# A change to a kernel

A Trainium2 kernel in Tile for eight cores. Each change is traced through the code before it is run; then its result is given, and at the end why.

## The inputs

From the reference program:

~~~python
kernel_name = 'mk_conv_seq_d1_conv_nchw256_3f3193'
~~~

The reference program's inputs, by name, type and shape, before any split over the cores:

~~~text
x: bfloat16 [32, 256, 28, 28]
L0_conv_w_conv1: bfloat16 [256, 256, 4, 3]
L0_conv_w_center: bfloat16 [256, 256, 1, 1]
L0_conv_b_center: bfloat16 [256]
L0_conv_gamma: bfloat16 [256]
L0_conv_beta: bfloat16 [256]
~~~

## The kernel

This version passes the check below.

~~~python
import ml_dtypes
import numpy as np
from concourse import mybir, bass
from concourse.libnrt import PhysicalAddress
from concourse.replica_groups import get_dma_mask_from_physical, logical_to_physical_core_id
BF = mybir.dt.bfloat16
F32 = mybir.dt.float32
ALU = mybir.AluOpType
ACTF = mybir.ActivationFunctionType
ENG = mybir.EngineType
EPS = 1e-5
NI = 4
HW = 784
def input_shard_spec():
    return {"x": (("core_a", "core_b", "hbm"), None, None, None)}
TAPS = [(-1, 1.0), (1, 1.0), (2, 1.0), (4, 1.0), (5, 1.0), (0, 1 / 2), (3, 1 / 2),
        (7, 1 / 11), (10, 1 / 11), (8, 1 / 11), (11, 1 / 11), (6, 1 / 14), (9, 1 / 14)]
VALID = [(0, 28, 0, 28), (0, 27, 0, 28), (0, 27, 1, 28), (1, 28, 0, 28), (1, 28, 0, 27),
         (0, 28, 0, 27), (0, 28, 1, 28),
         (0, 26, 0, 28), (2, 28, 0, 28), (0, 27, 2, 28), (1, 28, 0, 26), (0, 28, 0, 26), (0, 28, 2, 28)]
SHIFT = [(0, 0), (1, 0), (1, -1), (-1, 0), (-1, 1)]
WBATCH = [(0, 1), (1, 5), (5, 7), (7, 11), (11, 13)]
ORDER = [0, 1, 2, 3, 4, 5, 6, 7, 8, 9, 10, 11, 12]
GROUPS = [(0, 128, 1), (128, 64, 2), (192, 32, 4), (224, 32, 4)]
def kernel(tc, ins, outs):
    nc = tc.nc
    x = ins["x"].rearrange("i c h w -> c i (h w)")
    w1 = ins["L0_conv_w_conv1"]
    wc = ins["L0_conv_w_center"]
    out = outs[0].rearrange("i c h w -> i c (h w)")
    ident_np = np.eye(128, dtype=np.float32)
    sel_np = np.zeros((128, 3, 128), np.float32)
    p = np.arange(128)
    for k, (m, wgt) in enumerate([(128, 1 / 8), (64, 1 / 16), (32, 1 / 32)]):
        sel_np[:, k, :] = ((p[:, None] % m) == (p[None, :] % m)) * wgt
    ident_d = nc.inline_tensor(ident_np.astype(ml_dtypes.bfloat16))
    sel_d = nc.inline_tensor(sel_np.reshape(128, 384))
    with (
        tc.sbuf_pool(name="sb", bufs=1) as pool,
        tc.sbuf_pool(name="rot", bufs=2) as rot,
        tc.psum_pool(name="ps", bufs=1) as pp,
        tc.tile_pool(name="dr", bufs=1, space=bass.MemoryType.DRAM) as dpool,
    ):
        xc = [pool.tile([128, 2, HW], BF, name=f"xc{i}") for i in range(NI)]
        xp = [pool.tile([128, 2, 30, 32], BF, name=f"xp{i}") for i in range(2)]
        v2 = [pool.tile([128, 2, 29, 28], BF, name=f"v2_{i}") for i in range(NI)]
        S = [[pool.tile([128, 2, VALID[t][1] - VALID[t][0], VALID[t][3] - VALID[t][2]], BF, name=f"s{t}_{i}")
              for i in range(NI)] for t in range(7, 13)]
        h2 = pool.tile([128, 2, 36, 32], BF, name="h2")
        h3 = pool.tile([128, 2, 36, 30], BF, name="h3")
        h5s = [pool.tile([128, 2, 36, 28], BF, name=f"h5_{k}") for k in range(2)]
        b32s = [pool.tile([128, 2, 33, 30], BF, name=f"b32_{k}") for k in range(2)]
        b33 = pool.tile([128, 2, 30, 30], BF, name="b33")
        b34 = pool.tile([128, 2, 31, 30], BF, name="b34")
        wraw = [[pool.tile([128, 128, 12], BF, name=f"wraw{ct}", tag=f"wraw{ct}") for ct in range(2)] for o in range(2)]
        wcr = pool.tile([128, 2, 256], BF, name="wcr")
        wt = [[pool.tile([128, 2 * (b - a), 128], BF, name=f"wt{o}_{a}") for (a, b) in WBATCH] for o in range(2)]
        ident = pool.tile([128, 128], BF, name="ident")
        sel = pool.tile([128, 3, 128], F32, name="sel")
        warm = pool.tile([128, 512], BF, name="warm")
        ones8 = pool.tile([8, 1], F32, name="ones8")
        eps_t = pool.tile([128, 1], F32, name="eps_t")
        convA = pool.tile([128, NI, HW], BF, name="convA")
        prm = pool.tile([3, 256], BF, name="prm")
        prmx = pool.tile([3, 4, 128], BF, name="prmx")
        par = pool.tile([128, 4, 3], F32, name="par")
        ys = [pool.tile([128, n, HW], BF, name=f"y{g}") for g, n in enumerate((4, 2, 1, 1))]
        res = [None] + [pool.tile([128, n, HW], BF, name=f"res{g}") for g, n in ((1, 2), (2, 1), (3, 1))]
        rs = [pool.tile([8, 256], F32, name=f"rs{g}") for g in range(4)]
        recv = [dpool.tile([8, 128, 4 // GROUPS[g][2], HW], BF, name=f"recv{g}") for g in range(4)]
        nc.sync.dma_start(out=xc[0][:], in_=x[:, 0, :].rearrange("(k p) f -> p k f", p=128))
        nc.scalar.dma_start(out=ident[:], in_=nc_const(nc, ident_d))
        nc.scalar.dma_start(out=wcr[:], in_=wc.rearrange("(o p) c h w -> p o (c h w)", p=128))
        w1r = w1.rearrange("o c h w -> o c (h w)")
        for ct in range(2):
            nc.sync.dma_start(out=wraw[0][ct][:], in_=w1r[0:128, ct * 128:ct * 128 + 128, :])
        for i in range(1, NI):
            nc.sync.dma_start(out=xc[i][:], in_=x[:, i, :].rearrange("(k p) f -> p k f", p=128))
        for ct in range(2):
            nc.sync.dma_start(out=wraw[1][ct][:], in_=w1r[128:256, ct * 128:ct * 128 + 128, :])
        nc.scalar.dma_start(out=sel[:].rearrange("p a b -> p (a b)"), in_=nc_const(nc, sel_d))
        for k, nm in enumerate(("gamma", "beta", "b_center")):
            nc.scalar.dma_start(out=prm[k:k + 1, :], in_=ins["L0_conv_" + nm].rearrange("(a c) -> a c", a=1))
        for pr in range(2):
            nc.scalar.dma_start(out=res[1][:, pr, :], in_=ins["x"][2 * pr:2 * pr + 2, 128:192].rearrange("i c h w -> i c (h w)"))
        for g in (2, 3):
            c0 = GROUPS[g][0]
            nc.scalar.dma_start(out=res[g][:, 0, :], in_=ins["x"][:, c0:c0 + 32].rearrange("i c h w -> i c (h w)"))
        nc.vector.memset(xp[0][:], 0.0)
        for t, n in ((h2, 36), (h3, 36)):
            nc.gpsimd.memset(t[:, :, 0:4, :], 0.0)
            nc.gpsimd.memset(t[:, :, 32:36, :], 0.0)
        for k in range(2):
            nc.gpsimd.memset(b32s[k][:, :, 0:2, :], 0.0)
            nc.gpsimd.memset(b32s[k][:, :, 31:33, :], 0.0)
            nc.gpsimd.memset(h5s[k][:, :, 0:4, :], 0.0)
            nc.gpsimd.memset(h5s[k][:, :, 32:36, :], 0.0)
        nc.vector.memset(warm[:], 0.0)
        nc.vector.memset(xp[1][:], 0.0)
        nc.vector.memset(ones8[:], 1.0)
        nc.vector.memset(eps_t[:], EPS)
        def prep_weights(o):
            for bi, (a, b) in enumerate(WBATCH):
                pt = pp.tile([128, 1024], BF, name="wps", tag="conv", bufs=7)
                n = 0
                for t in range(a, b):
                    for ct in range(2):
                        bn = TAPS[t][0]
                        src = wcr[:, o, ct * 128:ct * 128 + 128] if bn < 0 else wraw[o][ct][:, :, bn]
                        nc.tensor.transpose(pt[:, n * 128:n * 128 + 128], src, ident[:])
                        n += 1
                nc.scalar.activation(wt[o][bi][:].rearrange("p a b -> p (a b)"), pt[:, 0:n * 128], ACTF.Copy, scale=TAPS[a][1])
        def wblk(o, t, ct, c0, n):
            for bi, (a, b) in enumerate(WBATCH):
                if a <= t < b:
                    return wt[o][bi][:, 2 * (t - a) + ct, c0:c0 + n]
        def add(o_, a_, b_):
            nc.vector.tensor_tensor(o_, a_, b_, ALU.add)
        def pad_image(i):
            X = xp[i % 2][:, :, 1:29, 2:30]
            src = xc[i][:].rearrange("p k (r c) -> p k r c", c=28)
            if i == 0:
                nc.vector.tensor_copy(X, src)
            else:
                nc.scalar.activation(X, src, ACTF.Copy)
        def pair_rows(i):
            src = xc[i][:].rearrange("p k (r c) -> p k r c", c=28)
            nc.gpsimd.tensor_tensor(v2[i][:, :, 1:28, :], src[:, :, 0:27, :], src[:, :, 1:28, :], ALU.add)
            nc.gpsimd.tensor_copy(v2[i][:, :, 0:29:28, :], src[:, :, 0:28:27, :])
        def pool_image(i):
            X = xp[i % 2]
            b32, h5 = b32s[i % 2], h5s[i % 2]
            gadd = lambda o_, a_, b_: nc.gpsimd.tensor_tensor(o_, a_, b_, ALU.add)
            add(h2[:, :, 4:32, 0:31], X[:, :, 1:29, 0:31], X[:, :, 1:29, 1:32])
            add(h3[:, :, 4:32, :], h2[:, :, 4:32, 0:30], X[:, :, 1:29, 2:32])
            add(b32[:, :, 2:31, :], h3[:, :, 3:32, :], h3[:, :, 4:33, :])
            add(h5[:, :, 4:32, :], h2[:, :, 4:32, 0:28], h3[:, :, 4:32, 2:30])
            gadd(S[0][i][:], b32[:, :, 5:31, 1:29], h5[:, :, 8:34, 0:28])
            gadd(S[1][i][:], b32[:, :, 2:28, 1:29], h5[:, :, 2:28, 0:28])
            add(b33[:], b32[:, :, 1:31, :], h3[:, :, 4:34, :])
            add(b34[:], b32[:, :, 0:31, :], b32[:, :, 2:33, :])
            add(S[2][i][:], b33[:, :, 3:30, 0:26], h2[:, :, 8:35, 0:26])
            add(S[3][i][:], b33[:, :, 0:27, 4:30], h2[:, :, 1:28, 5:31])
            add(S[4][i][:], b34[:, :, 3:31, 4:30], h2[:, :, 8:36, 5:31])
            add(S[5][i][:], b34[:, :, 0:28, 0:26], h2[:, :, 0:28, 0:26])
        def moving(t, ct, i, r0, r1):
            a, b, c0, c1 = VALID[t]
            if t < 5:
                dy, dx = SHIFT[t]
                return xc[i][:, ct].rearrange("p (r c) -> p r c", c=28)[:, r0 + dy:r1 + dy, c0 + dx:c1 + dx]
            if t == 5:
                return v2[i][:, ct, r0 + 1:r1 + 1, c0 + 1:c1 + 1]
            if t == 6:
                return v2[i][:, ct, r0:r1, c0 - 1:c1 - 1]
            return S[t - 7][i][:, ct, r0 - a:r1 - a, :]
        def new_tile():
            return pp.tile([128, 512], F32, name="cps", tag="conv", bufs=7)
        def conv_taps(ps, g, imgs, h, taps):
            c0, n, par_imgs = GROUPS[g]
            for t in taps:
                a, b, x0, x1 = VALID[t]
                r0, r1 = max(a, 14 * h), min(b, 14 * h + 14)
                for ct in range(2):
                    for j, i in enumerate(imgs):
                        o_ = ps[j * n:(j + 1) * n, 0:392].rearrange("p (r c) -> p r c", c=28)[:, r0 - 14 * h:r1 - 14 * h, x0:x1]
                        kw = {} if n == 128 else dict(tile_position=(0, j * n))
                        nc.tensor.matmul(o_, lhsT=wblk(c0 // 128, t, ct, c0 % 128, n), rhs=moving(t, ct, i, r0, r1),
                                         start=(t == 0 and ct == 0), stop=(t == ORDER[-1] and ct == 1), **kw)
        groups = [list(range(8))]
        with tc.manual_schedule(engines={ENG.PE, ENG.DVE, ENG.Activation, ENG.Pool}), tc.collective(replica_groups=groups, shared_outs=[r[:] for r in rs] + [r[:] for r in recv], sems=8) as cc:
            def send_stats(g, st):
                mv = pool.tile([128, 2], F32, name=f"mv{g}")
                nc.vector.bn_aggr(mv[:], st[:].rearrange("p a b -> p (a b)"))
                nc.vector.scalar_tensor_tensor(mv[:, 1:2], mv[:, 0:1], mv[:, 0:1], mv[:, 1:2], ALU.mult, ALU.add)
                pr = pp.tile([128, 512], F32, name="sps", tag="stat", bufs=1)
                k = min(g, 2)
                for q in range(2):
                    nc.tensor.matmul(pr[0:1, q * 128:q * 128 + 128], lhsT=mv[:, q:q + 1], rhs=sel[:, k, :], start=True, stop=True)
                row = pool.tile([1, 256], F32, name=f"row{g}")
                nc.scalar.activation(row[:], pr[0:1, 0:256], ACTF.Copy)
                inc = cc.remote_dma_broadcast_einops(rs[g][:], row[:], remote_sem=cc.sems[g], repeat="R p f -> S (R p) f")
                cc.wait_inc(cc.sems[g], inc, acquire=[rs[g][:]])
            def coefficients(g):
                pt = pp.tile([128, 512], F32, name="sps2", tag="stat", bufs=1)
                for q in range(2):
                    nc.tensor.matmul(pt[:, q:q + 1], lhsT=rs[g][:, q * 128:q * 128 + 128], rhs=ones8[:], start=True, stop=True)
                tot = pool.tile([128, 8], F32, name=f"tot{g}")
                nc.vector.tensor_copy(tot[:, 0:2], pt[:, 0:2])
                m, e2, nv, sd, a, nm, sh = (tot[:, q:q + 1] for q in range(7))
                nc.vector.scalar_tensor_tensor(nv, m, m, e2, ALU.mult, ALU.subtract)
                nc.vector.tensor_scalar(nv, nv, 0.0, -1.0, ALU.min, ALU.mult)
                nc.scalar.activation(sd, nv, ACTF.Sqrt, bias=eps_t[:])
                nc.vector.tensor_tensor(nm, m, par[:, g, 2:3], ALU.add)
                nc.vector.tensor_tensor(nm, par[:, g, 2:3], nm, ALU.subtract)
                nc.vector.reciprocal(sd, sd)
                nc.vector.tensor_tensor(a, sd, par[:, g, 0:1], ALU.mult)
                nc.vector.scalar_tensor_tensor(sh, nm, a, par[:, g, 1:2], ALU.mult, ALU.add)
                return a, sh
            def epilogue(g, a, sh, k, src, resid):
                z = rot.tile([128, 392], F32, name="z", bufs=3)
                nc.vector.scalar_tensor_tensor(z[:], src, a, resid, ALU.mult, ALU.add)
                dst = ys[g][:].rearrange("p i f -> p (i f)")[:, k * 392:(k + 1) * 392]
                nc.scalar.activation(dst, z[:], ACTF.Relu, bias=sh)
            def deliver(g):
                c0, n, par_imgs = GROUPS[g]
                nj = 4 // par_imgs
                for arm in tc.SwitchCoreId([ENG.Pool, ENG.SP], n=128):
                    r = arm.logical % 8
                    if r == 0:
                        cc.wait_entry_barrier(synchronizes=[])
                        if par_imgs == 1:
                            nc.sync.dma_start(out=out[0:4, c0:c0 + n, :].rearrange("i c f -> c i f"), in_=ys[g][:])
                        else:
                            for q in range(nj):
                                nc.sync.dma_start(out=out[par_imgs * q:par_imgs * (q + 1), c0:c0 + n, :], in_=ys[g][:, q, :])
                        tot = 0
                        for s in range(1, 8):
                            sp = arm.logical + s
                            m = get_dma_mask_from_physical(logical_to_physical_core_id(sp), arm.pa.phys)
                            tot += bin(m).count("1")
                        cc.wait_inc(cc.sems[4 + g], tot, acquire=[recv[g][:]])
                        for q in range(nj):
                            for i in range(par_imgs):
                                k = q * par_imgs + i
                                nc.sync.dma_start(
                                    out=out[4 + k:32:4, c0:c0 + n, :].rearrange("s c f -> c s f"),
                                    in_=recv[g][1:8, i * n:(i + 1) * n, q, :].rearrange("s c f -> c s f"))
                    else:
                        dst = PhysicalAddress.from_phys(logical_to_physical_core_id(arm.logical - r))
                        m = get_dma_mask_from_physical(arm.pa.phys, dst.phys)
                        o_ = recv[g][r]
                        cc.remote_dma(o_, ys[g][:], remote_sem=cc.sems[4 + g], pid=dst.pnc, routing_id=dst.rid, dma_engine_mask=m)
            wps = pp.tile([128, 512], F32, name="wps0", tag="stat", bufs=1)
            for _ in range(10):
                nc.tensor.matmul(wps[:], lhsT=warm[:, 0:128], rhs=warm[:], start=True, stop=True)
            pad_image(0)
            prep_weights(0)
            pad_image(1)
            for i in range(NI):
                pair_rows(i)
            pool_image(0)
            L0, L1 = ORDER[:7], ORDER[7:]
            A = {}
            for i, h in ((0, 0), (0, 1), (1, 0), (1, 1)):
                A[i, h] = new_tile()
                conv_taps(A[i, h], 0, [i], h, L0)
            prep_weights(1)
            for i, h in ((2, 0), (2, 1), (3, 0)):
                A[i, h] = new_tile()
                conv_taps(A[i, h], 0, [i], h, L0)
            pad_image(2)
            pool_image(1)
            pad_image(3)
            pool_image(2)
            for g, (c0, n, reps) in enumerate(GROUPS):
                for j in range(reps):
                    nc.scalar.activation(prmx[:, g, j * n:(j + 1) * n], prm[:, c0:c0 + n], ACTF.Copy)
            ppar = pp.tile([128, 512], F32, name="ppar", tag="stat", bufs=1)
            for g in range(4):
                nc.tensor.matmul(ppar[:, 3 * g:3 * g + 3], lhsT=prmx[:, g, :], rhs=ident[0:3, 0:3], start=True, stop=True)
            nc.scalar.activation(par[:].rearrange("p a b -> p (a b)"), ppar[:, 0:12], ACTF.Copy)
            def finish_A(i, h):
                conv_taps(A[i, h], 0, [i], h, L1)
                nc.scalar.activation(convA[:, i, 392 * h:392 * h + 392], A[i, h][:, 0:392], ACTF.Copy)
            finish_A(0, 0)
            finish_A(0, 1)
            A[3, 1] = new_tile()
            conv_taps(A[3, 1], 0, [3], 1, L0)
            finish_A(1, 0)
            finish_A(1, 1)
            pool_image(3)
            stA = pool.tile([128, 8, 6], F32, name="stA")
            for i in (2, 3):
                for h in range(2):
                    finish_A(i, h)
            for i in range(NI):
                for h in range(2):
                    nc.vector.bn_stats(stA[:, 2 * i + h, :], convA[:, i, 392 * h:392 * h + 392])
            def close(g):
                a, sh = coefficients(g)
                for k, src in enumerate(srcs[g]):
                    if g == 0:
                        i, h = k // 2, k % 2
                        resid = xc[i][:, 0, 392 * h:392 * h + 392]
                    else:
                        resid = res[g][:].rearrange("p i f -> p (i f)")[:, k * 392:(k + 1) * 392]
                    epilogue(g, a, sh, k, src, resid)
                deliver(g)
            srcs = {0: [convA[:, i, 392 * h:392 * h + 392] for i in range(NI) for h in range(2)]}
            stats = {0: stA}
            for g in range(1, 4):
                c0, n, par_imgs = GROUPS[g]
                nj = 4 // par_imgs
                srcs[g] = []
                stats[g] = pool.tile([128, 2 * nj, 6], F32, name=f"st{g}")
                for k in range(2 * nj):
                    q, h = k // 2, k % 2
                    imgs = list(range(q * par_imgs, (q + 1) * par_imgs))
                    ps = new_tile()
                    if k == 0:
                        conv_taps(ps, g, imgs, h, ORDER[:4])
                        send_stats(g - 1, stats[g - 1])
                        conv_taps(ps, g, imgs, h, ORDER[4:])
                    elif k == 1:
                        conv_taps(ps, g, imgs, h, ORDER[:8])
                        close(g - 1)
                        conv_taps(ps, g, imgs, h, ORDER[8:])
                    else:
                        conv_taps(ps, g, imgs, h, ORDER)
                    nc.vector.bn_stats(stats[g][:, k, :], ps[:, 0:392])
                    srcs[g].append(ps[:, 0:392])
            send_stats(3, stats[3])
            close(3)
def nc_const(nc, t):
    return t[:, :]
~~~

## The check

Each version is built for the chip and then run in the instruction-level simulator with its race detector on. The run must end, and the outputs must be finite and agree with the reference within bounds. A version can fail by a data race, a semaphore race, a deadlock, NaN or inf, wrong values, a read of memory that it has not written, or a refusal by the build. The simulator fills memory that was never written with NaN and refuses most reads of bytes that still belong to an earlier tile. Tile gives a tile its slot at its first write; tiles of one tag take their slots in the order in which the code first writes them, while other ready work may be reordered; a deadlock over slots is found when the kernel is built.

## Change 1, to the kernel above

~~~diff
--- before.py
+++ after.py
@@ -42,16 +42,15 @@
         tc.tile_pool(name="dr", bufs=1, space=bass.MemoryType.DRAM) as dpool,
     ):
         xc = [pool.tile([128, 2, HW], BF, name=f"xc{i}") for i in range(NI)]
-        xp = [pool.tile([128, 2, 30, 32], BF, name=f"xp{i}") for i in range(2)]
         v2 = [pool.tile([128, 2, 29, 28], BF, name=f"v2_{i}") for i in range(NI)]
         S = [[pool.tile([128, 2, VALID[t][1] - VALID[t][0], VALID[t][3] - VALID[t][2]], BF, name=f"s{t}_{i}")
-              for i in range(NI)] for t in range(7, 13)]
-        h2 = pool.tile([128, 2, 36, 32], BF, name="h2")
-        h3 = pool.tile([128, 2, 36, 30], BF, name="h3")
-        h5s = [pool.tile([128, 2, 36, 28], BF, name=f"h5_{k}") for k in range(2)]
-        b32s = [pool.tile([128, 2, 33, 30], BF, name=f"b32_{k}") for k in range(2)]
-        b33 = pool.tile([128, 2, 30, 30], BF, name="b33")
-        b34 = pool.tile([128, 2, 31, 30], BF, name="b34")
+              for i in range(NI)] for t in (7, 9, 11)]
+        b32 = [pool.tile([128, 2, 33, 32], BF, name=f"b32_{i}") for i in range(NI)]
+        b33 = [pool.tile([128, 2, 30, 32], BF, name=f"b33_{i}") for i in range(NI)]
+        b34 = [pool.tile([128, 2, 31, 32], BF, name=f"b34_{i}") for i in range(NI)]
+        h2s = [pool.tile([128, 2, 36, 32], BF, name=f"h2_{k}") for k in range(2)]
+        h5s = [pool.tile([128, 2, 36, 32], BF, name=f"h5_{k}") for k in range(2)]
+        h3 = pool.tile([128, 2, 36, 32], BF, name="h3")
         wraw = [[pool.tile([128, 128, 12], BF, name=f"wraw{ct}", tag=f"wraw{ct}") for ct in range(2)] for o in range(2)]
         wcr = pool.tile([128, 2, 256], BF, name="wcr")
         wt = [[pool.tile([128, 2 * (b - a), 128], BF, name=f"wt{o}_{a}") for (a, b) in WBATCH] for o in range(2)]
@@ -68,37 +67,46 @@
         res = [None] + [pool.tile([128, n, HW], BF, name=f"res{g}") for g, n in ((1, 2), (2, 1), (3, 1))]
         rs = [pool.tile([8, 256], F32, name=f"rs{g}") for g in range(4)]
         recv = [dpool.tile([8, 128, 4 // GROUPS[g][2], HW], BF, name=f"recv{g}") for g in range(4)]
-        nc.sync.dma_start(out=xc[0][:], in_=x[:, 0, :].rearrange("(k p) f -> p k f", p=128))
-        nc.scalar.dma_start(out=ident[:], in_=nc_const(nc, ident_d))
+        def load_x(eng, i):
+            eng.dma_start(out=xc[i][:], in_=x[:, i, :].rearrange("(k p) f -> p k f", p=128))
+        nc.sync.dma_start(out=ident[:], in_=nc_const(nc, ident_d))
+        load_x(nc.sync, 0)
         nc.scalar.dma_start(out=wcr[:], in_=wc.rearrange("(o p) c h w -> p o (c h w)", p=128))
         w1r = w1.rearrange("o c h w -> o c (h w)")
         for ct in range(2):
             nc.sync.dma_start(out=wraw[0][ct][:], in_=w1r[0:128, ct * 128:ct * 128 + 128, :])
         for i in range(1, NI):
-            nc.sync.dma_start(out=xc[i][:], in_=x[:, i, :].rearrange("(k p) f -> p k f", p=128))
+            load_x(nc.sync, i)
+        for i in (2, 3):
+            nc.sync.dma_start(out=v2[i][:, :, 0:28, :].rearrange("p k r c -> p k (r c)"),
+                              in_=x[:, i, :].rearrange("(k p) f -> p k f", p=128))
         for ct in range(2):
             nc.sync.dma_start(out=wraw[1][ct][:], in_=w1r[128:256, ct * 128:ct * 128 + 128, :])
-        nc.scalar.dma_start(out=sel[:].rearrange("p a b -> p (a b)"), in_=nc_const(nc, sel_d))
         for k, nm in enumerate(("gamma", "beta", "b_center")):
-            nc.scalar.dma_start(out=prm[k:k + 1, :], in_=ins["L0_conv_" + nm].rearrange("(a c) -> a c", a=1))
+            nc.sync.dma_start(out=prm[k:k + 1, :], in_=ins["L0_conv_" + nm].rearrange("(a c) -> a c", a=1))
+        nc.sync.dma_start(out=sel[:].rearrange("p a b -> p (a b)"), in_=nc_const(nc, sel_d))
         for pr in range(2):
-            nc.scalar.dma_start(out=res[1][:, pr, :], in_=ins["x"][2 * pr:2 * pr + 2, 128:192].rearrange("i c h w -> i c (h w)"))
+            nc.sync.dma_start(out=res[1][:, pr, :], in_=ins["x"][2 * pr:2 * pr + 2, 128:192].rearrange("i c h w -> i c (h w)"))
         for g in (2, 3):
             c0 = GROUPS[g][0]
-            nc.scalar.dma_start(out=res[g][:, 0, :], in_=ins["x"][:, c0:c0 + 32].rearrange("i c h w -> i c (h w)"))
-        nc.vector.memset(xp[0][:], 0.0)
-        for t, n in ((h2, 36), (h3, 36)):
-            nc.gpsimd.memset(t[:, :, 0:4, :], 0.0)
-            nc.gpsimd.memset(t[:, :, 32:36, :], 0.0)
-        for k in range(2):
-            nc.gpsimd.memset(b32s[k][:, :, 0:2, :], 0.0)
-            nc.gpsimd.memset(b32s[k][:, :, 31:33, :], 0.0)
-            nc.gpsimd.memset(h5s[k][:, :, 0:4, :], 0.0)
-            nc.gpsimd.memset(h5s[k][:, :, 32:36, :], 0.0)
+            nc.sync.dma_start(out=res[g][:, 0, :], in_=ins["x"][:, c0:c0 + 32].rearrange("i c h w -> i c (h w)"))
         nc.vector.memset(warm[:], 0.0)
-        nc.vector.memset(xp[1][:], 0.0)
         nc.vector.memset(ones8[:], 1.0)
         nc.vector.memset(eps_t[:], EPS)
+        for k in range(2):
+            nc.vector.memset(h2s[k][:], 0.0)
+        nc.vector.memset(h3[:, :, 3:4, 0:30], 0.0)
+        nc.vector.memset(h3[:, :, 32:34, 0:30], 0.0)
+        def borders(i):
+            if i < 2:
+                nc.gpsimd.memset(h5s[i][:, :, 2:4, :], 0.0)
+                nc.gpsimd.memset(h5s[i][:, :, 32:34, :], 0.0)
+                nc.gpsimd.memset(h5s[i][:, :, 4:32, 28:32], 0.0)
+            nc.gpsimd.memset(b32[i][:, :, 0:2, :], 0.0)
+            nc.gpsimd.memset(b32[i][:, :, 31:33, :], 0.0)
+            nc.gpsimd.memset(b32[i][:, :, 2:31, 30:32], 0.0)
+            nc.gpsimd.memset(b33[i][:, :, :, 30:32], 0.0)
+            nc.gpsimd.memset(b34[i][:, :, :, 30:32], 0.0)
         def prep_weights(o):
             for bi, (a, b) in enumerate(WBATCH):
                 pt = pp.tile([128, 1024], BF, name="wps", tag="conv", bufs=7)
@@ -116,33 +124,37 @@
                     return wt[o][bi][:, 2 * (t - a) + ct, c0:c0 + n]
         def add(o_, a_, b_):
             nc.vector.tensor_tensor(o_, a_, b_, ALU.add)
-        def pad_image(i):
-            X = xp[i % 2][:, :, 1:29, 2:30]
-            src = xc[i][:].rearrange("p k (r c) -> p k r c", c=28)
-            if i == 0:
-                nc.vector.tensor_copy(X, src)
+        def rows(t):
+            return t.rearrange("p k (r c) -> p k r c", c=28)
+        def flat(t, a, n):
+            return t.rearrange("p k r c -> p k (r c)")[:, :, a:a + n]
+        def pair_rows(i):
+            src = rows(xc[i][:])
+            if i < 2:
+                nc.gpsimd.tensor_tensor(v2[i][:, :, 1:28, :], src[:, :, 0:27, :], src[:, :, 1:28, :], ALU.add)
+                nc.gpsimd.tensor_copy(v2[i][:, :, 0:29:28, :], src[:, :, 0:28:27, :])
             else:
-                nc.scalar.activation(X, src, ACTF.Copy)
-        def pair_rows(i):
-            src = xc[i][:].rearrange("p k (r c) -> p k r c", c=28)
-            nc.gpsimd.tensor_tensor(v2[i][:, :, 1:28, :], src[:, :, 0:27, :], src[:, :, 1:28, :], ALU.add)
-            nc.gpsimd.tensor_copy(v2[i][:, :, 0:29:28, :], src[:, :, 0:28:27, :])
+                nc.gpsimd.dma_start(out=flat(v2[i][:], 28, 756), in_=xc[i][:, :, 0:756], accum_op=ALU.add)
+                nc.gpsimd.tensor_copy(v2[i][:, :, 28, :], src[:, :, 27, :])
+        def edges(i):
+            nc.scalar.activation(h2s[i % 2][:, :, 4:32, 1:30:28], rows(xc[i][:])[:, :, :, 0:28:27], ACTF.Copy)
         def pool_image(i):
-            X = xp[i % 2]
-            b32, h5 = b32s[i % 2], h5s[i % 2]
-            gadd = lambda o_, a_, b_: nc.gpsimd.tensor_tensor(o_, a_, b_, ALU.add)
-            add(h2[:, :, 4:32, 0:31], X[:, :, 1:29, 0:31], X[:, :, 1:29, 1:32])
-            add(h3[:, :, 4:32, :], h2[:, :, 4:32, 0:30], X[:, :, 1:29, 2:32])
-            add(b32[:, :, 2:31, :], h3[:, :, 3:32, :], h3[:, :, 4:33, :])
-            add(h5[:, :, 4:32, :], h2[:, :, 4:32, 0:28], h3[:, :, 4:32, 2:30])
-            gadd(S[0][i][:], b32[:, :, 5:31, 1:29], h5[:, :, 8:34, 0:28])
-            gadd(S[1][i][:], b32[:, :, 2:28, 1:29], h5[:, :, 2:28, 0:28])
-            add(b33[:], b32[:, :, 1:31, :], h3[:, :, 4:34, :])
-            add(b34[:], b32[:, :, 0:31, :], b32[:, :, 2:33, :])
-            add(S[2][i][:], b33[:, :, 3:30, 0:26], h2[:, :, 8:35, 0:26])
-            add(S[3][i][:], b33[:, :, 0:27, 4:30], h2[:, :, 1:28, 5:31])
-            add(S[4][i][:], b34[:, :, 3:31, 4:30], h2[:, :, 8:36, 5:31])
-            add(S[5][i][:], b34[:, :, 0:28, 0:26], h2[:, :, 0:28, 0:26])
+            X = rows(xc[i][:])
+            h2, h5 = h2s[i % 2], h5s[i % 2]
+            B2, B3, B4 = b32[i], b33[i], b34[i]
+            add(h2[:, :, 4:32, 2:29], X[:, :, :, 0:27], X[:, :, :, 1:28])
+            add(h3[:, :, 4:32, 0:28], h2[:, :, 4:32, 0:28], X)
+            nc.vector.tensor_copy(h3[:, :, 4:32, 28:30], h2[:, :, 4:32, 28:30])
+            add(h5[:, :, 4:32, 0:28], h2[:, :, 4:32, 0:28], h3[:, :, 4:32, 2:30])
+            add(B2[:, :, 2:31, 0:30], h3[:, :, 3:32, 0:30], h3[:, :, 4:33, 0:30])
+            nc.gpsimd.tensor_tensor(S[0][i][:], B2[:, :, 5:31, 1:29], h5[:, :, 8:34, 0:28], ALU.add)
+            add(B3[:, :, :, 0:30], B2[:, :, 1:31, 0:30], h3[:, :, 4:34, 0:30])
+            add(B4[:, :, :, 0:30], B2[:, :, 0:31, 0:30], B2[:, :, 2:33, 0:30])
+            add(S[1][i][:], B3[:, :, 3:30, 0:26], h2[:, :, 8:35, 0:26])
+            add(S[2][i][:], B4[:, :, 3:31, 4:30], h2[:, :, 8:36, 5:31])
+            nc.gpsimd.dma_start(out=flat(B2[:], 2 * 32 + 1, 25 * 32 + 28), in_=flat(h5[:], 2 * 32, 25 * 32 + 28), accum_op=ALU.add)
+            nc.gpsimd.dma_start(out=flat(B3[:], 4, 26 * 32 + 26), in_=flat(h2[:], 32 + 5, 26 * 32 + 26), accum_op=ALU.add)
+            nc.gpsimd.dma_start(out=flat(B4[:], 0, 27 * 32 + 26), in_=flat(h2[:], 0, 27 * 32 + 26), accum_op=ALU.add)
         def moving(t, ct, i, r0, r1):
             a, b, c0, c1 = VALID[t]
             if t < 5:
@@ -152,7 +164,13 @@
                 return v2[i][:, ct, r0 + 1:r1 + 1, c0 + 1:c1 + 1]
             if t == 6:
                 return v2[i][:, ct, r0:r1, c0 - 1:c1 - 1]
-            return S[t - 7][i][:, ct, r0 - a:r1 - a, :]
+            if t == 8:
+                return b32[i][:, ct, r0 - a + 2:r1 - a + 2, 1:29]
+            if t == 10:
+                return b33[i][:, ct, r0 - a:r1 - a, 4:30]
+            if t == 12:
+                return b34[i][:, ct, r0 - a:r1 - a, 0:26]
+            return S[(t - 7) // 2][i][:, ct, r0 - a:r1 - a, :]
         def new_tile():
             return pp.tile([128, 512], F32, name="cps", tag="conv", bufs=7)
         def conv_taps(ps, g, imgs, h, taps):
@@ -233,12 +251,18 @@
             wps = pp.tile([128, 512], F32, name="wps0", tag="stat", bufs=1)
             for _ in range(10):
                 nc.tensor.matmul(wps[:], lhsT=warm[:, 0:128], rhs=warm[:], start=True, stop=True)
-            pad_image(0)
+            act0 = pool.tile([1, 1], F32, name="act0")
+            nc.scalar.activation(act0[:], eps_t[0:1, :], ACTF.Sqrt)
+            borders(0)
+            pair_rows(0)
+            edges(0)
             prep_weights(0)
-            pad_image(1)
-            for i in range(NI):
-                pair_rows(i)
+            edges(1)
+            pair_rows(1)
             pool_image(0)
+            pair_rows(2)
+            pair_rows(3)
+            borders(1)
             L0, L1 = ORDER[:7], ORDER[7:]
             A = {}
             for i, h in ((0, 0), (0, 1), (1, 0), (1, 1)):
@@ -248,10 +272,11 @@
             for i, h in ((2, 0), (2, 1), (3, 0)):
                 A[i, h] = new_tile()
                 conv_taps(A[i, h], 0, [i], h, L0)
-            pad_image(2)
             pool_image(1)
-            pad_image(3)
+            borders(2)
+            edges(2)
             pool_image(2)
+            borders(3)
             for g, (c0, n, reps) in enumerate(GROUPS):
                 for j in range(reps):
                     nc.scalar.activation(prmx[:, g, j * n:(j + 1) * n], prm[:, c0:c0 + n], ACTF.Copy)
@@ -268,6 +293,7 @@
             conv_taps(A[3, 1], 0, [3], 1, L0)
             finish_A(1, 0)
             finish_A(1, 1)
+            edges(3)
             pool_image(3)
             stA = pool.tile([128, 8, 6], F32, name="stA")
             for i in (2, 3):
~~~

### Trace

1. Inventory, in the diff's order.
 - Tiles: `xp` is removed. `S` keeps t = 7, 9, 11. `b32`, `b33`, `b34` become one per image at width 32. `h2s` and `h5s` are pairs of width 32, and `h3` is single.
 - Loads: `ident`, `prm`, `sel`, `res` move to `nc.sync`. `v2[2]` and `v2[3]` rows 0:28 are loaded from x.
 - Memsets: whole `h2s`, `h3` rows 3 and 32:34, and a new `borders(i)` on GpSimd.
 - `pad_image` goes. `edges`, `rows`, `flat` arrive. `pair_rows` uses an accumulating DMA for i >= 2.
 - `pool_image`: three S sums stay, and three accumulating DMAs work in place on B2, B3, B4.
 - `moving`: t = 8, 10, 12 read b32, b33, b34, and S is indexed `(t - 7) // 2`.
 - Schedule: new `act0`, and new places for borders, pair_rows and edges.

2. Space, per partition.
 - Removed: xp 2·3840 = 7680, and S for t = 8, 10, 12: 4·(2912+2808+2912) = 34528.
 - Added: b32 16896−7920 = 8976; b33 15360−3600 = 11760; b34 15872−3720 = 12152; h2 +4608; h5 +1152; h3 +288. These total 38936.
 - The net is 3272 bytes less, before small padding. `act0` is 4 bytes. Space is not a concern.

3. Does h2 hold the old values without padding? Old h2[j] = x[j−2]+x[j−1].
 - `h2[:, :, 4:32, 2:29]` gets X[0:27]+X[1:28], so j = 2 is x0+x1 and j = 28 is x26+x27.
 - `1:30:28` is columns 1 and 29, fed by `0:28:27`, columns 0 and 27, as the old zero padding gave.
 - Columns 0, 30, 31 and rows 0:4, 32:36 are zero from `memset(h2s[k][:], 0.0)`, and nothing overwrites them in a later image. Equal.

4. h3 old: h2[j] + x[j], with zero beyond 27. New columns 0:28 add X, and columns 28:30 copy h2. Reads are rows 3:32 and 4:33 (B2), 4:34 (B3) and 4:32 (h5). Rows 3, 32, 33 are memset over columns 0:30, and every read ends at column 30 or before. Nothing is unwritten.

5. In-place B2, t = 8. Old: b32[2:28, 1:29] + h5[2:28, 0:28].
 - The DMA takes 25·32+28 = 828 elements from h5 at 64 (row 2, col 0) to B2 at 65 (row 2, col 1). The first element pairs (2,0) with (2,1); the last is offset 827, h5 (27,27) with B2 (27,28).
 - Between rows, h5 columns 28:31 are added to B2 columns 29, 30, 31 and column 0 of the next row. h5 columns 28:32 of rows 4:32 and all of rows 2:4 are zeroed by `borders`. B2 columns 30:32 are memset. All bytes are initialised.
 - `b32[i][:, ct, r0 - a + 2:...]` with a = 2 gives rows 2 to 27, columns 1:29. Correct.
 - For images 2 and 3, are the h5 borders still there? DVE writes only `4:32, 0:28`, so yes.

6. In-place B3, t = 10. Old: b33[0:27, 4:30] + h2[1:28, 5:31]. Length is 858, from h2 37 (row 1, col 5) to B3 4. The last offset, 857, is h2 (27,30) with B3 (26,29). Spill lands in columns 30, 31, 0–3, finite and outside `4:30`. B3 columns 30:32 are memset. S[1] reads B3 columns 0:26, which would see the spill, but it is issued before the DMA in program order, so Tile must make the DMA wait for it.

7. In-place B4, t = 12: length 890 from offset 0 on both sides, last element (27,25). Spill reaches columns 26–31, outside `0:26`. S[2] reads `4:30` and stands earlier. S indices: 7→0, 9→1, 11→2, and the three sums match old S[0], S[2], S[4] operand for operand.

8. Could an accumulate overtake a reader of B2? S[0] is on GpSimd; B3 and B4 are on DVE. The Trainium skill's DMA page warns that nothing holds bytes under an accumulate, so the order needs a completion wait. The DMA's destination overlaps all of these reads, which precede it in the trace, so Tile records the WAR edges and emits waits. PE's later reads of b32/b33/b34 are RAW on the DMA's completion. Destinations name each element once. This closes by tracking on the same tiles.

9. Pair rows for i = 2, 3. The sync load gives rows 0:28 = x. Accumulating `xc[:, :, 0:756]` at 28 covers rows 1 to 27 with x rows 0 to 26. Row 28 is copied from x row 27. This equals the old result: row 0 = x0, row 28 = x27. The load to accumulate order is a WAW/RAW on v2, tracked as in step 8.

10. Legality. The skill's DMA page ties accumulation to GpSimd issue, and that is `nc.gpsimd.dma_start`. No cast occurs: bf16 to bf16. Both sides have partitions in dim 0, with 2 runs of about 1.7 KB. Whether the builder objects to a bf16 accumulate is not shown; each destination receives one addend, rounded to bf16 like the sum it replaces. GpSimd touches no PSUM. DVE inputs all start at partition 0.

11. Order and deadlock under the manual schedule.
 - ACT: act0 (eps_t memset earlier), edges(0), prep_weights(0), edges(1), prep_weights(1), edges(2). edges(2) rewrites h2s[0] and waits for image 0's DVE reads and DMAs.
 - Pool: borders(0), pair_rows(0), pair_rows(1), image 0's S and DMAs, pair_rows(2), pair_rows(3), borders(1), image 1. Image 0 on Pool waits on DVE, which waits on edges(0) and borders(0) only. PE's taps 5 and 6 for images 2 and 3 wait on Pool, without a return edge.
 - edges(3) rewrites h2s[1] after image 1's DMAs. It sits after finish_A(1,1), which needs those DMAs anyway.
 - Each borders(i) precedes pool_image(i).
 No cycle appears.

12. The sync queue: `wraw[1]` shares one slot per tag with `wraw[0]`, so it waits for prep_weights(0). In code order prm, sel and res now stand behind it. prep_weights(0) needs ident, wcr, wraw[0], all earlier or on scalar. The first prm reader is the prmx copy, later on ACT. It progresses.

13. Weighing: no value, initialisation or ordering fault was found. The riskiest new access is the accumulate into B2 beside the reads for S[0], B3 and B4; it is closed by those reads preceding it on the same tile. A builder refusal of a bf16 accumulating DMA stays a small possibility. The forecast is a pass.

Verdict before the run: it passes the check (chance of passing: 79 in 100).

### Result

The version passed the check.

## Why change 1 passed

A near version read memory that it had not written, or went out of bounds:

~~~text
concourse.bass_interp.WorkerFailure: Worker process crashed during simulation: 1 (exit code 1), 2 (exit code 1), 3 (exit code 1), 4 (exit code 1), 5 (exit code 1), 6 (exit code 1), 7 (exit code 1), 8 (exit code 1)
Worker 1 raised RuntimeError: Attempt to read data for sbuf tensor v2_2_113 (id: 12) accessed memory that's partially uninitialized
(The other workers' errors are in this exception's `raised`, and on stderr.)
~~~

From that version to this one:

~~~diff
--- before.py
+++ after.py
@@ -259,7 +259,9 @@
             prep_weights(0)
             edges(1)
+            pair_rows(1)
             pool_image(0)
+            pair_rows(2)
+            pair_rows(3)
             borders(1)
-            pair_rows(1)
             L0, L1 = ORDER[:7], ORDER[7:]
             A = {}
@@ -272,6 +274,4 @@
                 conv_taps(A[i, h], 0, [i], h, L0)
             pool_image(1)
-            pair_rows(2)
-            pair_rows(3)
             borders(2)
             edges(2)
~~~

The near version broke on where `pair_rows(2)` and `pair_rows(3)` stand. `v2[2]` is built in three parts: a load of rows 0:28, a GpSimd accumulating DMA over rows 1 to 27, and a copy into row 28. Tap 5 then reads `v2[i][:, ct, r0 + 1:r1 + 1, ...]`; for h = 1 that is rows 15 to 28. Tap 5 is in `L0`, so PE first reads v2[2] in the loop `for i, h in ((2, 0), (2, 1), (3, 0))`.

Tile derives dependencies from the access history, so a read waits only for writes that the code issues before it. In this version `pair_rows(2)` and `pair_rows(3)` follow `pool_image(0)`, before all the `conv_taps` calls, so the matmuls wait for the accumulate and for the copy into row 28.

In the near version both calls stood after `pool_image(1)`, behind that loop. Only the load preceded the reads, so row 28 had no earlier writer. The message names `v2_2` as "partially uninitialized"; of the reads of v2[2] issued before those calls, only tap 5 of (2, 1) touches row 28, since tap 6 stops at row 27. Tap 5 of (2, 0) reads rows 1 to 14, which would have held plain x instead of pair sums (not run to its end). `pair_rows(1)` preceded its readers in both versions.

The in-place accumulates into B2, B3 and B4 follow their earlier readers, and their taps come later in `finish_A`.

On a chip. No chip run of this version is shown, and a pass in the simulator leaves that open.

The trace in hindsight. Step 9 and step 11 decided it: the three writers of v2, and "PE's taps 5 and 6 for images 2 and 3 wait on Pool". The trace did not quote that the calls stand before the (2, 0), (2, 1), (3, 0) loop, which is what the near version lacked, and step 13 ranked the B2 accumulate as riskiest instead.

Step 11 is false in "which waits on edges(0) and borders(0) only": the DVE adds of image 0 also read `xc[0]`, so they wait for its load on `nc.sync`. No cycle follows from that. Step 5 is off by one in "h5 columns 28:31": four columns, 28:32, are added between rows, and the zeroing that it cites covers all four.

The space total in step 2 recounts to 3272 bytes less. The pass settles step 10's doubt: the builder accepts the bf16 accumulating DMAs.

To carry over. When a buffer is filled in stages and its later stages are moved in the code, check that every stage is issued before the first reader that needs it, including the last row that only one stage writes.
